# A change to a kernel

A Trainium2 kernel in raw Bass for eight cores. Each change is traced through the code before it is run; then its result is given, and at the end why.

## The kernel

This version passes the check below. Parts that the changes do not touch are left out, as marked.

~~~python
import concourse.bass as bass
from concourse import mybir
from contextlib import ExitStack
FP32, FP16, FP8 = mybir.dt.float32, mybir.dt.float16, mybir.dt.float8e5
ALU, ACT, AX = mybir.AluOpType, mybir.ActivationFunctionType, mybir.AxisListType
CORES = 8
WS = 8
NP = WS * WS
NW = 8
PX = NW * NP
NQ = PX // 128
STEPS = (0, -1, 1)
XB = 4
CB = 2
OB = 2
def qkv_row_order(C, PC):
    rows = [range(0, C), range(2 * C, 2 * C + PC), range(C, 2 * C), range(2 * C + PC, 2 * C + 2 * PC),
            range(2 * C + 2 * PC, 3 * C)]
    return [i for r in rows for i in r]
def metaformer_block_kernel(nc, x_chan, x_pix, conv_rows, dw_taps, matrices, rel_table, out):
    N, C = x_chan.shape[0], x_chan.shape[1]
    HEADS = rel_table.shape[0]
    HD = C // HEADS
    PAIRS = HEADS // 2
    PC = 2 * HD
    KA = C + 1
    CONV = 3 * C
    WIDE = 2 * 128
    DY = 3 * CONV
    E = 128 - C
    KR = 3 * E + 6
    MT = (matrices.shape[1] - 128 - NW // 2 * PC - 7 - NP - C) // (1 + 128 + C)
    HID = MT * 128
    SIDE = 2 * WS - 1
    REL_RUN = (WS - 1) * SIDE + WS
    TILE_M = [C + PC, C + PC, PC]
    ctx = ExitStack()
    with ctx:
        ctx.enter_context(nc.allow_non_contiguous_dma(reason="small weights and the bias table"))
        def sb(name, shape, dt=FP32):
            return ctx.enter_context(nc.sbuf_tensor(name, shape, dt))
        def sem(name):
            return ctx.enter_context(nc.semaphore(name))
        mats = sb("mats", [128, matrices.shape[1]])
        at = 0
        def part(rows, cols):
            nonlocal at
            at += cols
            return mats[0:rows, at - cols:at]
# ... lines 50 to 55 left out
        w2_f = part(128, MT * C)
        eps = sb("eps", [128, 2, NQ])
        rows = sb("rows", [128, 3, C + 11])
        dw_all = sb("dw_all", [KA, 3, DY])
# ... lines 60 to 83 left out
        xc = sb("xc", [C, CB, PX])
        xp = sb("xp", [128, XB, NQ, C])
        ln_st, ln_mv = sb("ln_st", [128, 2, NQ, 6]), sb("ln_mv", [128, 2, NQ, 2])
        ln_var, ln_log, ln_y, ln_ta, ln_tb, ln_r, ln_nb = (
            sb(f"ln_{n}", [128, 2, NQ]) for n in ("var", "log", "y", "ta", "tb", "r", "nb"))
        xn = [sb(f"xn{i}", [128, NQ, C]) for i in (1, 2)]
        x1_pix = sb("x1_pix", [128, NQ, C])
        xa = sb("xa", [128, 2, PX], FP16)
        xb = sb("xb", [128, 2, PX], FP16)
# ... lines 93 to 130 left out
        fb16 = sb("fb16", [C, PX], FP16)
        o_sb = sb("o_sb", [C, OB, PX])
        conv_ps = [ctx.enter_context(nc.psum_tensor(f"conv_ps{j}", [128, PX], FP32)) for j in range(3)]
        turn_ps = ctx.enter_context(nc.psum_tensor("turn_ps", [128, 2, 512], FP32))
        wide_ps = ctx.enter_context(nc.psum_tensor("wide_ps", [128, 3, 512], FP32))
# ... lines 136 to 142 left out
        s_xp = [sem(f"s_xp{i}") for i in range(XB)]
        s_o = [sem(f"s_o{i}") for i in range(OB)]
        s_thirds = [sem(f"s_thirds{i}") for i in range(2)]
        s_kx = [sem(f"s_kx{i}") for i in range(2)]
        s_v = [sem(f"s_v{i}") for i in range(2)]
        names = ("cva cvb cvc qv kv v2 qsq ksq qss kss qkcl qkln qky qkta qktb qkr qn kn "
                 "tq tk qT kT sp p_sp z_sp rz_sp gps g_ch gm_ch gs_ch "
                 "e_ch z_ch rz_ch a_ch aT_ch vps vn ups u0 u1 attps att_sb yps x1 x2ps x2q hps h16 hb16 hq fps f16 "
                 "fb16 out xps1 xh_hi xh_lo xT2 xs2").split()
        names += "st1 st2 mv1 mv2 lnvar lnlog lny lnta lntb lnr lnnb xn1 xn2".split()
        done = {n: sem("s_" + n) for n in names}
        def after(eng, name, unit, per=1):
            if 0 <= unit < N:
                eng.wait_ge(done[name], (unit + 1) * per)
        def after_latest(eng, *steps):
            for step in steps:
                if 0 <= step[1] < N:
                    return after(eng, *step)
        def live(unit):
            return 0 <= unit < N
        LAG = 5
        def after_set(eng, name, u):
            eng.wait_ge(done[name], u + 1)
        def sides(u):
            return slice(0 if live(u) else 1, 2 if live(u - LAG) else 1)
        PARTS = [STEPS[i] + 1 for i in range(3)]
        UPPER_MOVES = 2
        MOVES = 8
        BIAS_MOVES = 3
        THIRDS = 5
        PARTED = HEADS
        def parted(eng, unit):
            if 0 <= unit < N:
                eng.wait_ge(s_kx[unit % 2], 16 * PARTED * (unit // 2 + 1))
        V_PARTS = 2 + NW // 2
        def gathered(eng, unit):
            if 0 <= unit < N:
                eng.wait_ge(s_v[unit % 2], 16 * V_PARTS * (unit // 2 + 1))
        ROW = WS * 2
        def by_pair(ap):
            return ap.rearrange("p (i r m) -> p i r m", r=WS, m=ROW)
        def unpaired(ap):
            return ap.rearrange("p (i n h) -> p i h n", n=NP, h=2)
        def both_heads():
            return wide_ps[0:C, 0:2, :].rearrange("p h (i a n) -> p (h i) a n", a=2, n=NP)
        def by_half(ap):
            return ap.rearrange("p (i h n) -> p i h n", n=NP, h=2)
        def per_window(ap):
            return ap.rearrange("p (w n) -> p w n", n=NP)
        SLOTS = range(-5, N - 3)
        LAST_SLOTS = range(N - 3, N + 2)
        def units(t):
            return t + 5, t + 4, t + 3, t + 2, t + 1, t, t - 1
        def last_units(t):
            return *units(t)[3:], (t - 2 if t > LAST_SLOTS[0] else -1)
        FILLS = 6
        PREPS = 6
        TURNS = 6
        block = ctx.enter_context(nc.Block())
        @block.sync
        def _(sp):
            def load_pix(u):
                if live(u):
                    after(sp, "xn1", u - XB, NQ)
                    sp.dma_start(xp[:, u % XB, :, :], x_pix[u]).then_inc(s_xp[u % XB], 16)
            def load_chan(u):
                if live(u):
                    after(sp, "x1", u - CB)
                    sp.dma_start(xc[:, u % CB, :], x_chan[u]).then_inc(s_xc[u % CB], 16)
            def part_heads(n):
                after(sp, "kn", n)
                after(sp, "sp", n - 2, PAIRS)
                for h in range(HEADS):
                    rows_h = slice(h * HD, (h + 1) * HD)
                    sp.dma_start(kx[rows_h, n % 2, :, h % 2, :], per_window(kn[rows_h, :])).then_inc(s_kx[n % 2], 16)
            def gather_v(n):
                after(sp, "qv", n)
                after(sp, "v2", n)
                after(sp, "kv", n)
                after(sp, "vps", n - 2)
                side = n % 2
                sp.dma_start(v_sb[0:PC, side, :], qv_sb[C:C + PC, side, :]).then_inc(s_v[side], 16)
                for i in range(NW // 2):
                    sp.dma_start(v_sb[2 * PC:C, side, i * 2 * NP:(i + 1) * 2 * NP],
                                 v2_sb[i * PC:(i + 1) * PC, side, :]).then_inc(s_v[side], 16)
                sp.dma_start(v_sb[PC:2 * PC, side, :], kv_sb[C:C + PC, side, :]).then_inc(s_v[side], 16)
            def move_thirds(a):
                after(sp, "xh_hi", a)
                side = a % 2
                sp.dma_start(xa[C:128, side, :], xa[E:2 * E, side, :]).then_inc(s_thirds[side], 16)
                sp.dma_start(xb[C:128, side, :], xa[0:E, side, :]).then_inc(s_thirds[side], 16)
                for dy in STEPS:
                    r0, r1 = max(0, -dy), WS - max(0, dy)
                    sp.dma_start(by_pair(xr[(dy + 1) * E:(dy + 2) * E, side, :])[:, :, r0:r1, :],
                                 by_pair(xa[2 * E:C, side, :])[:, :, r0 + dy:r1 + dy, :]).then_inc(s_thirds[side], 16)
            sp.dma_start(rows[:, :, :], conv_rows).then_inc(s_rows, 16)
            load_pix(0)
            sp.dma_start(dw_all[:, :, :].rearrange("p k o -> p (k o)"),
                         bass.AP(dw_taps.tensor, 0, [[0, KA], [1, 3 * DY]])).then_inc(s_taps, 16)
            load_pix(1)
            for half in range(2):
                for rn in range(WS):
                    p0 = half * NP + rn * WS
                    sp.dma_start(
                        rel_rows[p0:p0 + WS, :, 0:REL_RUN],
                        bass.AP(rel_table.tensor, rn * SIDE,
                                [[1, WS], [SIDE * SIDE, HEADS], [1, REL_RUN]])).then_inc(s_rel, 16)
            for u in range(2, XB):
                load_pix(u)
            sp.wait_ge(s_hi, 3)
            for dst in (conv_a, conv_b):
                sp.dma_start(dst[0:C, :, :], fold_hi[0:C, :, :]).then_inc(s_upper, 16)
            for dy in range(3):
                sp.dma_start(conv_r[3 * E + dy:3 * E + dy + 1, :], fold_hi[C:KA, dy, :]).then_inc(s_w, 16)
            sp.wait_ge(s_lo, 3)
            sp.dma_start(conv_b[C:128, :, :], fold_lo[0:E, :, :]).then_inc(s_w, 16)
            sp.dma_start(conv_a[C:128, :, :], fold_lo[E:2 * E, :, :]).then_inc(s_w, 16)
            for dy in range(3):
                sp.dma_start(conv_r[dy * E:(dy + 1) * E, :], fold_lo[2 * E:C, dy, :]).then_inc(s_w, 16)
            sp.wait_ge(s_fill, FILLS)
            for t in SLOTS:
                b, a, c, n, s, m, g = units(t)
                if live(n):
                    gather_v(n)
                    part_heads(n)
                if live(a):
                    move_thirds(a)
                load_chan(m + CB)
                if live(g):
                    after(sp, "out", g)
                    sp.dma_start(out[g], o_sb[:, g % OB, :]).then_inc(s_o[g % OB], 16)
                if a >= 0:
                    load_pix(a + XB)
            for t in LAST_SLOTS:
                n, s, m, g, f = last_units(t)
                if live(n):
                    gather_v(n)
                    part_heads(n)
                load_chan(m + CB)
                if live(f):
                    after(sp, "out", f)
                    sp.dma_start(out[f], o_sb[:, f % OB, :]).then_inc(s_o[f % OB], 16)
            for b in range(OB):
                sp.wait_ge(s_o[b], 16 * (N // OB))
        @block.scalar
        def _(act):
            act.dma_start(mats[:, :], matrices).then_inc(s_mats, 16)
            nc.scalar.preload_act_table_set("natural_log_exp_and_others")
            def guess(u):
                i = sides(u)
                after_set(act, "lnvar", u)
                nc.scalar.activation(ln_log[:, i, :], ln_var[:, i, :], ACT.Ln).then_inc(done["lnlog"], 1)
                after_set(act, "lnlog", u)
                nc.scalar.activation(ln_y[:, i, :], ln_log[:, i, :], ACT.Exp, scale=-0.5).then_inc(done["lny"], 1)
            act.wait_ge(s_turned, TURNS)
            nc.scalar.activation(wT[:, :], turn_ps[0:KA, 0, 0:CONV], ACT.Copy).then_inc(s_wT, 1)
            act.wait_ge(s_fill, FILLS)
            guess(0)
            for i, dy in enumerate(PARTS):
                act.wait_ge(s_fold, i + 1)
                nc.scalar.activation(fold_hi[:, dy, :], folded[:, dy, :], ACT.Copy).then_inc(s_hi, 1)
            def evacuate(u, j, dst, name, sq_name, sum_name):
                gathered(act, u - 2)
                nc.scalar.activation(by_half(dst[:, u % 2, :]), unpaired(conv_ps[j][:, :]), ACT.Copy,
                                     scale=unscale[:, j:j + 1]).then_inc(done[name], 1)
                after(act, sum_name, u - 1)
                nc.scalar.activation(qk_sq[:, j, :], conv_ps[j][0:C, :], ACT.Square,
                                     scale=unscale[0:C, j:j + 1]).then_inc(done[sq_name], 1)
            def evacuate_v2(c):
                after(act, "cvc", c)
                gathered(act, c - 2)
                nc.scalar.activation(v2_sb[:, c % 2, :].rearrange("p (h n) -> p h n", h=2),
                                     conv_ps[2][:, 0:2 * NP].rearrange("p (n h) -> p h n", h=2), ACT.Copy,
                                     scale=unscale[:, 2:3]).then_inc(done["v2"], 1)
            def spatial_exp(s, r):
                act.wait_ge(done["sp"], s * PAIRS + r + 1)
                nc.scalar.activation(p_sp[:, s % 2, r, :, :, :].rearrange("p w a n -> p (w a n)"), wide_ps[:, r, :],
                                     ACT.Exp).then_inc(done["p_sp"], 1)
            def weighted_v(m):
                after(act, "ups", m)
                nc.scalar.activation(per_window(u_sb), both_heads()[:, :, 0, :], ACT.Copy, scale=row_parity[:, 0:1])\
                   .then_inc(done["u0"], 1)
            def guess_norms(n):
                after(act, "qkcl", n)
                nc.scalar.activation(qk_ln[:, :, :], qk_cl[:, :, :], ACT.Ln).then_inc(done["qkln"], 1)
                after(act, "qkln", n)
                nc.scalar.activation(qk_y[:, :, :], qk_ln[:, :, :], ACT.Exp, scale=-0.5)\
                  .then_inc(done["qky"], 1)
            def spatial_exps(s):
                after(act, "ups", s - 2)
                after(act, "z_sp", s - 2)
                for r in range(PAIRS):
                    spatial_exp(s, r)
            def channel_exp(s):
                after(act, "gs_ch", s)
                nc.scalar.activation(e_ch[:, :, :], gs_ch[:, :, :], ACT.Exp).then_inc(done["e_ch"], 1)
            def attended(m):
                after(act, "attps", m)
                nc.scalar.activation(att_sb[:, :], wide_ps[0:C, 1, :], ACT.Copy).then_inc(done["att_sb"], 1)
            def eight_bits(g, bank):
                after(act, "x2ps", g)
                nc.scalar.activation(x2q[:, :], conv_ps[bank][0:C, :], ACT.Copy, saturate=False)\
                  .then_inc(done["x2q"], 1)
            def hidden_sums(g):
                after(act, "hps", g)
                nc.scalar.activation(h16[:, :, :], wide_ps[:, :, :], ACT.Copy).then_inc(done["h16"], 1)
            def turned_qk(n):
                after(act, "tq", n)
                nc.scalar.activation(qT[:, :, :].rearrange("p a c -> p (a c)"), turn_ps[:, 0, 0:NQ * C],
                                     ACT.Copy).then_inc(done["qT"], 1)
                after(act, "tk", n)
                nc.scalar.activation(kT[:, :, :].rearrange("p a c -> p (a c)"), turn_ps[:, 1, 0:NQ * C],
                                     ACT.Copy).then_inc(done["kT"], 1)
            def hidden_bits(g):
                after(act, "hb16", g, MT)
                nc.scalar.activation(hq[:, :, :], hb16[:, :, :], ACT.Copy, saturate=False)\
                  .then_inc(done["hq"], 1)
            def attended_pixels(m):
                after(act, "xT2", m)
                nc.scalar.activation(x1_pix[:, :, :].rearrange("p j c -> p (j c)"), conv_ps[2][:, 0:NQ * C],
                                     ACT.Copy).then_inc(done["xs2"], 1)
            def network_sums(g, bank):
                after(act, "fps", g)
                after(act, "fb16", g - 1)
                nc.scalar.activation(f16[:, :], bank[0:C, :], ACT.Copy).then_inc(done["f16"], 1)
            for t in SLOTS:
                b, a, c, n, s, m, g = units(t)
                if live(n):
                    after(act, "cvb", n)
                    evacuate(n, 1, kv_sb, "kv", "ksq", "kss")
                if live(c):
                    evacuate_v2(c)
                if live(n):
                    guess_norms(n)
                if live(m):
                    weighted_v(m)
                if live(s):
                    spatial_exps(s)
                if live(s):
                    channel_exp(s)
                if live(a):
                    after(act, "xps1", a)
                    nc.scalar.activation(xa[0:C, a % 2, :], conv_ps[1][0:C, :], ACT.Copy)\
                      .then_inc(done["xh_hi"], 1)
                if a == 0:
                    act.wait_ge(s_lo, 3)
                    for dy in range(3):
                        act.dma_start(conv_r[3 * E + 3 + dy:3 * E + 4 + dy, :], fold_lo[C:KA, dy, :])\
                           .then_inc(s_bias, 16)
                if live(g):
                    eight_bits(g, 2)
                if live(m):
                    attended(m)
                if live(n):
                    turned_qk(n)
                if live(g):
                    hidden_sums(g)
                if live(c):
                    after(act, "cva", c)
                    evacuate(c, 0, qv_sb, "qv", "qsq", "qss")
                if live(m):
                    attended_pixels(m)
                if live(g):
                    hidden_bits(g)
                if live(g):
                    network_sums(g, wide_ps[:, 2, :])
                if b > 0 and (live(b) or live(m)):
                    guess(b)
            for t in LAST_SLOTS:
                n, s, m, g, f = last_units(t)
                if live(n):
                    after(act, "cvb", n)
                    evacuate(n, 1, kv_sb, "kv", "ksq", "kss")
                if live(m):
                    weighted_v(m)
                if live(f):
                    network_sums(f, conv_ps[0])
                if live(n):
                    guess_norms(n)
                if live(s):
                    spatial_exps(s)
                if live(n):
                    turned_qk(n)
                if live(s):
                    channel_exp(s)
                if live(m):
                    attended(m)
                if live(g):
                    eight_bits(g, 1)
                if live(m):
                    attended_pixels(m)
                if live(g):
                    hidden_sums(g)
                if live(m):
                    guess(m + LAG)
                if live(g):
                    hidden_bits(g)
        @block.vector
        def _(dve):
            dve.wait_ge(s_rows, 16)
            for i, cols in enumerate((slice(0, KA), slice(C + 2, C + 11), slice(C + 1, C + 2))):
                last = nc.vector.tensor_reduce(row_max[:, :, i], rows[:, :, cols], AX.X, ALU.max,
                                               apply_absolute_value=True)
            last.then_inc(s_prep, 1)
            dve.wait_ge(s_prep, 1)
            nc.vector.tensor_tensor(row_scale[:, :], row_max[:, :, 0], row_max[:, :, 1], ALU.mult)\
              .then_inc(s_prep, 1)
            dve.wait_ge(s_prep, 2)
            nc.vector.tensor_tensor(row_scale[:, :], row_scale[:, :], row_max[:, :, 2], ALU.add)\
              .then_inc(s_prep, 1)
            dve.wait_ge(s_prep, 3)
# ... lines 454 to 467 left out
            def statistics(i, u, src):
                for j in range(NQ):
                    nc.vector.bn_stats(ln_st[:, i - 1, j, :], src(j)).then_inc(done[f"st{i}"], 1)
                after(dve, f"st{i}", u, NQ)
                for j in range(NQ):
                    nc.vector.bn_aggr(ln_mv[:, i - 1, j, :], ln_st[:, i - 1, j, :]).then_inc(done[f"mv{i}"], 1)
            def variances(u):
                i = sides(u)
                after(dve, "mv1", u, NQ)
                after(dve, "mv2", u - LAG, NQ)
                nc.vector.tensor_tensor(ln_var[:, i, :], ln_mv[:, i, :, 1], eps[:, i, :], ALU.add)\
                  .then_inc(done["lnvar"], 1)
            def refine(u, step):
                i = sides(u)
                if step == 0:
                    after_set(dve, "lny", u)
                    nc.vector.scalar_tensor_tensor(ln_ta[:, i, :], ln_y[:, i, :], -0.5, ln_y[:, i, :],
                                                   ALU.mult, ALU.mult).then_inc(done["lnta"], 1)
                if step == 1:
                    after_set(dve, "lnta", u)
                    nc.vector.tensor_tensor(ln_tb[:, i, :], ln_var[:, i, :], ln_ta[:, i, :], ALU.mult)\
                      .then_inc(done["lntb"], 1)
                if step == 2:
                    after_set(dve, "lntb", u)
                    after(dve, "xn1", u - 1, NQ)
                    after(dve, "xn2", u - 1 - LAG, NQ)
                    nc.vector.scalar_tensor_tensor(ln_r[:, i, :], ln_tb[:, i, :], 1.5, ln_y[:, i, :],
                                                   ALU.add, ALU.mult).then_inc(done["lnr"], 1)
                if step == 3:
                    after_set(dve, "lnr", u)
                    nc.vector.scalar_tensor_tensor(ln_nb[:, i, :], ln_mv[:, i, :, 0], -1.0, ln_r[:, i, :],
                                                   ALU.mult, ALU.mult).then_inc(done["lnnb"], 1)
            def sum_squares(n, half, sq_name, name):
                after(dve, sq_name, n)
                nc.vector.tensor_reduce(qk_ss[:, half, :].rearrange("p (i h) -> p i h", h=2),
                                        unpaired(qk_sq[:, half, :]), AX.X, ALU.add).then_inc(done[name], 1)
            def refine_all(u):
                for step in range(4):
                    refine(u + LAG, step)
            def refine_norms(u, step):
                if step == 0:
                    after(dve, "qky", u)
                    nc.vector.scalar_tensor_tensor(qk_ta[:, :, :], qk_y[:, :, :], -0.5, qk_y[:, :, :],
                                                   ALU.mult, ALU.mult).then_inc(done["qkta"], 1)
                if step == 1:
                    after(dve, "qkta", u)
                    nc.vector.tensor_tensor(qk_tb[:, :, :], qk_ta[:, :, :], qk_cl[:, :, :], ALU.mult)\
                      .then_inc(done["qktb"], 1)
                if step == 2:
                    after(dve, "qktb", u)
                    nc.vector.scalar_tensor_tensor(qk_r[:, :, :], qk_tb[:, :, :], 1.5, qk_y[:, :, :],
                                                   ALU.add, ALU.mult).then_inc(done["qkr"], 1)
            def unit_norm(n, j, dst, src, name):
                nc.vector.tensor_tensor(per_window(dst), per_window(src[0:C, n % 2, :]),
                                        qk_r[:, j, :].unsqueeze(2).to_broadcast([C, NW, NP]),
                                        ALU.mult).then_inc(done[name], 1)
            def fold(i, dy):
                def tiles(ap):
                    return ((ap[:, 0:3 * WIDE], 0, WIDE), (ap[:, 3 * WIDE:DY], WIDE, CONV))
# ... lines 527 to 538 left out
            def lower_half(i, dy):
                dve.wait_ge(s_hi, i + 1)
                nc.vector.tensor_tensor(fold_lo[:, dy, :], folded[:, dy, :], fold_hi[:, dy, :], ALU.subtract)\
                  .then_inc(s_lo, 1)
            def setup_between(b, s):
# ... lines 544 to 586 left out
                if s == 0:
                    dve.wait_ge(s_ffn, 3)
                    dve.wait_ge(s_fill, FILLS)
            def clamp_squares(n):
                after(dve, "kss", n)
                nc.vector.tensor_scalar(qk_cl[:, :, :], qk_ss[:, :, :], 1e-24, None, ALU.max)\
                  .then_inc(done["qkcl"], 1)
            def scale_scores(s):
                after(dve, "gps", s)
                nc.vector.scalar_tensor_tensor(
                    g_ch[:, :, :].rearrange("p (h w) c -> p h (w c)", h=2), turn_ps[0:C, :, 0:NW // 2 * PC],
                    temp_col, head_mask.unsqueeze(1).to_broadcast([C, 2, NW // 2 * PC]),
                    ALU.mult, ALU.add).then_inc(done["g_ch"], 1)
            def channel_max(s):
                after(dve, "g_ch", s)
                nc.vector.tensor_reduce(gm_ch[:, :], g_ch[:, :, :], AX.X, ALU.max).then_inc(done["gm_ch"], 1)
            def norm_q(n):
                after(dve, "sp", n - 2, PAIRS)
                after(dve, "tq", n - 2)
                after(dve, "qkr", n)
                unit_norm(n, 0, qn[:, n % 2, :], qv_sb, "qn")
            def norm_k(n):
                after(dve, "tk", n - 1)
                parted(dve, n - 1)
                unit_norm(n, 1, kn[:, :], kv_sb, "kn")
            def shift_scores(s):
                after(dve, "gm_ch", s)
                nc.vector.tensor_tensor(gs_ch[:, :, :], g_ch[:, :, :],
                                        gm_ch[:, :].unsqueeze(2).to_broadcast([C, NW, PC]),
                                        ALU.subtract).then_inc(done["gs_ch"], 1)
            def channel_sums(s):
                after(dve, "e_ch", s)
                nc.vector.tensor_reduce(z_ch[:, :], e_ch[:, :, :], AX.X, ALU.add).then_inc(done["z_ch"], 1)
            def channel_inverse(s):
                after(dve, "z_ch", s)
                nc.vector.reciprocal(rz_ch[:, :], z_ch[:, :]).then_inc(done["rz_ch"], 1)
            def channel_weights(s):
                after(dve, "rz_ch", s)
                nc.vector.tensor_tensor(a_ch[:, :, :], e_ch[:, :, :],
                                        rz_ch[:, :].unsqueeze(2).to_broadcast([C, NW, PC]),
                                        ALU.mult).then_inc(done["a_ch"], 1)
            def add_input(m):
                after(dve, "yps", m)
                dve.wait_ge(s_xc[m % CB], 16 * (m // CB + 1))
                after(dve, "out", m - 2)
                nc.vector.scalar_tensor_tensor(x1[:, m % 2, :], conv_ps[2][0:C, :], proj_bias,
                                               xc[:, m % CB, :], ALU.add, ALU.add).then_inc(done["x1"], 1)
            def hidden_bias(g):
                after(dve, "h16", g)
                for j in range(MT):
                    nc.vector.tensor_scalar(hb16[:, j, :], h16[:, j, :], b1_f[:, j:j + 1], 0.0,
                                            ALU.add, ALU.max).then_inc(done["hb16"], 1)
            def spatial_sums(s):
                after(dve, "p_sp", s, PAIRS)
                nc.vector.tensor_reduce(z_sp[:, :, :, :].rearrange("p r w a -> p (r w a)"),
                                        p_sp[:, s % 2, :, :, :, :].rearrange("p r w a n -> p (r w a) n"), AX.X, ALU.add)\
                  .then_inc(done["z_sp"], 1)
            def turn_weights(s):
                after(dve, "a_ch", s)
                for r in range(PAIRS):
                    ch = slice(r * PC, (r + 1) * PC)
                    nc.vector.transpose(aT_ch[ch, s % 2, :, ch], a_ch[ch, :, :]).then_inc(done["aT_ch"], 1)
            def spatial_inverse(s):
                after(dve, "z_sp", s)
                nc.vector.reciprocal(rz_sp[:, :, :, :], z_sp[:, :, :, :].rearrange("p r w a -> p w r a"))\
                  .then_inc(done["rz_sp"], 1)
            def statistics_2(m):
                after(dve, "xs2", m)
                statistics(2, m, lambda j: x1_pix[:, j, :])
            def divide_v(s):
                after(dve, "rz_sp", s)
                after(dve, "vps", s)
                nc.vector.tensor_tensor(
                    vn[:, :, :].rearrange("p w (h d) -> p (w h) d", d=HD),
                    turn_ps[:, 0, 0:NQ * C].rearrange("p (h d) -> p h d", d=HD),
                    rz_sp[:, :, :, :].rearrange("p w r a -> p (w r a)").unsqueeze(2)
                    .to_broadcast([128, NW // 2 * HEADS, HD]), ALU.mult).then_inc(done["vn"], 1)
            def second_heads(m):
                after(dve, "u0", m)
                nc.vector.scalar_tensor_tensor(per_window(u_sb), both_heads()[:, :, 1, :], row_parity[:, 1:2],
                                               per_window(u_sb), ALU.mult, ALU.add).then_inc(done["u1"], 1)
            def network_bias(g):
                after(dve, "f16", g)
                after(dve, "out", g - 1)
                nc.vector.tensor_scalar(fb16[:, :], f16[:, :], b2_f[:, 0:1], None, ALU.add)\
                  .then_inc(done["fb16"], 1)
            for t in SLOTS:
                b, a, c, n, s, m, g = units(t)
                if live(n):
                    sum_squares(n, 0, "qsq", "qss")
                    sum_squares(n, 1, "ksq", "kss")
                    clamp_squares(n)
                if a > 0 and (live(a) or live(g)):
                    for step in range(4):
                        refine(a, step)
                if live(n):
                    refine_norms(n, 0)
                    refine_norms(n, 1)
                if live(m):
                    second_heads(m)
                if live(n):
                    refine_norms(n, 2)
                if live(s):
                    scale_scores(s)
                    channel_max(s)
                if live(n):
                    norm_q(n)
                if live(s):
                    shift_scores(s)
                if live(n):
                    norm_k(n)
                if live(b):
                    dve.wait_ge(s_xp[b % XB], 16 * (b // XB + 1))
                    statistics(1, b, lambda j: xp[:, b % XB, j, :])
                if live(s):
                    channel_sums(s)
                    channel_inverse(s)
                if live(a):
                    after(dve, "xh_hi", a)
                    nc.vector.tensor_tensor(xb[0:C, a % 2, :], conv_ps[1][0:C, :], xa[0:C, a % 2, :],
                                            ALU.subtract).then_inc(done["xh_lo"], 1)
                if live(s):
                    channel_weights(s)
                    spatial_sums(s)
                if live(m):
                    add_input(m)
                if live(g):
                    hidden_bias(g)
                if live(s):
                    turn_weights(s)
                setup_between(b, s)
                if live(s):
                    spatial_inverse(s)
                if live(m):
                    statistics_2(m)
                if b > 0 and (live(b) or live(m)):
                    variances(b)
                if live(s):
                    divide_v(s)
                if live(g):
                    network_bias(g)
            for t in LAST_SLOTS:
                n, s, m, g, f = last_units(t)
                if live(n):
                    sum_squares(n, 0, "qsq", "qss")
                if live(n):
                    refine_all(g)
                if live(n):
                    sum_squares(n, 1, "ksq", "kss")
                    clamp_squares(n)
                if live(s):
                    scale_scores(s)
# ... lines 739 to 744 left out
                    channel_max(s)
                if live(n):
                    norm_k(n)
                if live(f):
                    network_bias(f)
                if live(m):
                    second_heads(m)
                if live(s):
                    shift_scores(s)
                    channel_sums(s)
                if live(s):
                    channel_inverse(s)
                    channel_weights(s)
                    spatial_sums(s)
                    turn_weights(s)
                if live(m):
                    add_input(m)
                if live(s):
                    spatial_inverse(s)
                    divide_v(s)
                if live(m):
                    statistics_2(m)
                    variances(m + LAG)
                if live(g):
                    hidden_bias(g)
                if live(m):
                    refine_all(m)
        @block.gpsimd
        def _(pool):
            fills = ((b_scaled[:, :, :], 0.0), (eps[:, 0, :], 1e-6), (eps[:, 1, :], 1e-5),
                     (xr[0:3 * E, :, :], 0.0), (kx[:, :, :, :, :], 0.0), (aT_ch[:, :, :, :], 0.0))
            for i, (dst, value) in enumerate(fills):
                nc.gpsimd.memset(dst, value).then_inc(s_fill, 1)
                pool.wait_ge(s_fill, i + 1)
            def normalise(i, u, src):
                after_set(pool, "lnnb", u if i == 1 else u + LAG)
                for j in range(NQ):
                    nc.gpsimd.tensor_scalar(xn[i - 1][:, j, :], src(j), ln_r[:, i - 1, j:j + 1],
                                            ln_nb[:, i - 1, j:j + 1], ALU.mult, ALU.add).then_inc(done[f"xn{i}"], 1)
            def add_residual(g):
                after(pool, "fb16", g)
                if g >= OB:
                    pool.wait_ge(s_o[g % OB], 16 * (g // OB))
                nc.gpsimd.tensor_tensor(o_sb[:, g % OB, :], x1[:, g % 2, :], fb16[:, :], ALU.add)\
                  .then_inc(done["out"], 1)
            for t in SLOTS:
                b, a, c, n, s, m, g = units(t)
                if live(g):
                    normalise(2, g, lambda j: x1_pix[:, j, :])
                if live(a):
                    after(pool, "xps1", a - 1)
                    normalise(1, a, lambda j: xp[:, a % XB, j, :])
                if live(g):
                    add_residual(g)
            for t in LAST_SLOTS:
                n, s, m, g, f = last_units(t)
                if live(n):
                    normalise(2, g, lambda j: x1_pix[:, j, :])
                if live(f):
                    add_residual(f)
                if live(m):
                    after(pool, "x2ps", g)
                    normalise(2, m, lambda j: x1_pix[:, j, :])
        @block.tensor
        def _(pe):
            mm = nc.tensor.matmul
            pe.wait_ge(s_mats, 16)
            pe.wait_ge(s_prep, PREPS)
            for i, src in enumerate((w_scaled, b_scaled)):
                for j, rows_j in enumerate(TILE_M):
                    o0 = j * TILE_M[0]
                    nc.tensor.transpose(turn_ps[0:KA, i, o0:o0 + rows_j], src[0:rows_j, j, :],
                                        ident[0:rows_j, 0:rows_j]).then_inc(s_turned, 1)
            def conv(c, j, first, last):
                def cols(dx):
                    return slice((dx + 1) * WIDE + j * 128, (dx + 1) * WIDE + (j + 1) * 128)
                for k in range(first, last + 1):
                    dy, dx = (STEPS[k // 3], STEPS[k % 3]) if k < 9 else (0, STEPS[k - 9])
                    r0, r1, c0, c1 = max(0, -dy), WS - max(0, dy), max(0, -dx), WS - max(0, dx)
                    def grid(ap, dr, dc):
                        return by_pair(ap)[:, :, r0 + dr:r1 + dr, (c0 + dc) * 2:(c1 + dc) * 2]
                    dst = grid(conv_ps[j][:, :], 0, 0)
                    def shifted(x):
                        return grid(x[:, c % 2, :], dy, dx)
                    if k < 9:
                        mm(dst, conv_a[:, dy + 1, cols(dx)], shifted(xa), start=(k == 0), stop=False)
                        mm(dst, conv_b[:, dy + 1, cols(dx)], shifted(xb), start=False, stop=False)
                    else:
                        step = mm(dst, conv_r[:, cols(dx)], shifted(xr), start=False, stop=(k == 11))
                if last == 11:
                    step.then_inc(done[("cva", "cvb")[j]], 1)
            def conv2(c):
                for k in range(12):
                    dy, dx = (STEPS[k // 3], STEPS[k % 3]) if k < 9 else (0, STEPS[k - 9])
                    r0, r1, c0, c1 = max(0, -dy), WS - max(0, dy), max(0, -dx), WS - max(0, dx)
                    cols = slice(3 * WIDE + (dx + 1) * PC, 3 * WIDE + (dx + 2) * PC)
                    if k < 9:
                        both = ((conv_a[:, dy + 1, cols], xa), (conv_b[:, dy + 1, cols], xb))
                    else:
                        both = ((conv_r[:, cols], xr),)
                    for w, x in both:
                        for i in range(NW // 2):
                            def grid(ap, dr, dc):
                                rows = ap.rearrange("p (r m) -> p r m", m=ROW)
                                return rows[:, r0 + dr:r1 + dr, (c0 + dc) * 2:(c1 + dc) * 2]
                            last = mm(grid(conv_ps[2][i * PC:(i + 1) * PC, 0:2 * NP], 0, 0), w,
                                      grid(x[:, c % 2, i * 2 * NP:(i + 1) * 2 * NP], dy, dx),
                                      start=(k == 0 and x is xa), stop=(k == 11))
                last.then_inc(done["cvc"], 1)
            def to_pixels(dst, src):
                for j in range(NQ):
                    last = nc.tensor.transpose(dst[:, j * C:(j + 1) * C], src[:, j * 128:(j + 1) * 128],
                                               ident[0:C, 0:C])
                return last
            def to_channels(dst, src):
                for j in range(NQ):
                    last = nc.tensor.transpose(dst[:, j * 128:(j + 1) * 128], src[:, j, :], ident)
                return last
            def scores(s):
                for w in range(NW):
                    half, col = w % 2 * NP, w // 2 * 2 * NP
                    for r in range(PAIRS):
                        ch = slice(r * PC, (r + 1) * PC)
                        last = mm(wide_ps[half:half + NP, r, col:col + 2 * NP], qn[ch, s % 2, w * NP:(w + 1) * NP],
                                  kx[ch, s % 2, w, :, :].rearrange("p a n -> p (a n)"),
                                  start=False, stop=(w >= NW - 2))
                        if w == NW - 1:
                            last.then_inc(done["sp"], 1)
            def biases(s):
                if s == 0:
                    pe.wait_ge(s_rel16, 1)
                for r in range(PAIRS):
                    mm(wide_ps[:, r, :].rearrange("p (w n) -> p w n", n=2 * NP),
                       fold16[:, :, :].rearrange("p h n -> p (h n)"),
                       rel_both[:, 2 * r:2 * r + 2, :].rearrange("p a n -> p (a n)").unsqueeze(1)
                       .to_broadcast([128, NW // 2, 2 * NP]), start=True, stop=False)
            def weigh_v(m):
                after(pe, "vn", m)
                after_latest(pe, ("h16", m - 2), ("p_sp", m, PAIRS))
                for w in range(NW // 2):
                    for r in range(PAIRS):
                        for h in range(2):
                            px = slice(h * NP, (h + 1) * NP)
                            last = mm(wide_ps[r * PC:(r + 1) * PC, h, w * 2 * NP:(w + 1) * 2 * NP],
                                      vn[px, w, r * PC:(r + 1) * PC],
                                      p_sp[px, m % 2, r, w, :, :].rearrange("p a n -> p (a n)"),
                                      start=True, stop=True)
                last.then_inc(done["ups"], 1)
            def channel_scores(s):
                after_latest(pe, ("qsq", s + 1), ("kT", s))
                for i in range(NW // 2):
                    for h in range(2):
                        p = slice(h * NP, (h + 1) * NP)
                        for r in range(PAIRS):
                            ch = slice(r * PC, (r + 1) * PC)
                            last = mm(turn_ps[ch, h, i * PC:(i + 1) * PC], qT[p, i, ch], kT[p, i, ch],
                                      start=True, stop=True)
                last.then_inc(done["gps"], 1)
            def spatial_scores(s):
                after(pe, "u1", s - 1)
                biases(s)
                parted(pe, s)
                after(pe, "qn", s)
                scores(s)
            def weigh_channels(m):
                if live(m + 1):
                    pe.wait_ge(done["p_sp"], (m + 1) * PAIRS + 2)
                after(pe, "u1", m)
                after(pe, "aT_ch", m, PAIRS)
                for i in range(NW):
                    w = i % (NW // 2) * 2 + i // (NW // 2)
                    last = mm(wide_ps[0:C, 1, w * NP:(w + 1) * NP], aT_ch[:, m % 2, i, :],
                              u_sb[:, i * NP:(i + 1) * NP], start=True, stop=True)
                last.then_inc(done["attps"], 1)
            def turn_normalised(g, bank):
                if not live(g + 5):
                    after(pe, "xn2", g, NQ)
                after(pe, "v2", g + 4)
                if bank == 1:
                    after(pe, "ksq", g + 3)
                to_channels(conv_ps[bank][0:C, :], xn[1]).then_inc(done["x2ps"], 1)
            def hidden_layer(g):
                after(pe, "x2q", g)
                after(pe, "att_sb", g + 1)
                if g == 0:
                    pe.wait_ge(s_ffn, 2)
                for j in range(MT):
                    last = mm(wide_ps[:, j, :], w1T[:, j * 128:(j + 1) * 128], x2q[:, :], start=True, stop=True)
                last.then_inc(done["hps"], 1)
            def project(m):
                if not live(m - 1) or not live(m + 3):
                    after(pe, "att_sb", m)
                    after(pe, "v2", m + 3)
                mm(conv_ps[2][0:C, :], projT, att_sb[:, :], start=True, stop=True).then_inc(done["yps"], 1)
            def turn_qk(n):
                after(pe, "kn", n)
                after(pe, "g_ch", n - 1)
                to_pixels(turn_ps[:, 0, :], qn[:, n % 2, :]).then_inc(done["tq"], 1)
                to_pixels(turn_ps[:, 1, :], kn).then_inc(done["tk"], 1)
            def turn_attended(m):
                after(pe, "x1", m)
                to_pixels(conv_ps[2], x1[:, m % 2, :]).then_inc(done["xT2"], 1)
            def output_layer(g, bank):
                after(pe, "hq", g)
                for j in range(MT):
                    last = mm(bank[0:C, :], w2T[:, j * C:(j + 1) * C], hq[:, j, :],
                              start=(j == 0), stop=(j == MT - 1))
                last.then_inc(done["fps"], 1)
            def turn_v(s):
                after(pe, "kT", s + 1)
                if not live(s + 1):
                    after(pe, "g_ch", s)
                gathered(pe, s)
                to_pixels(turn_ps[:, 0, :], v_sb[:, s % 2, :]).then_inc(done["vps"], 1)
            for t in SLOTS:
                b, a, c, n, s, m, g = units(t)
                if live(c):
                    if c == 0:
                        pe.wait_ge(s_edge, 1)
                        pe.wait_ge(s_upper, 16 * UPPER_MOVES)
                        pe.wait_ge(s_w, 16 * MOVES)
                        pe.wait_ge(s_bias, 16 * BIAS_MOVES)
                        after(pe, "xh_lo", c)
                    pe.wait_ge(s_thirds[c % 2], 16 * THIRDS * (c // 2 + 1))
                    after(pe, "xs2", g)
                    conv2(c)
                    after(pe, "qsq", n)
                    conv(c, 0, 0, 4)
                if live(m):
                    weigh_v(m)
                if live(s):
                    channel_scores(s)
                if live(c):
                    conv(c, 0, 5, 8)
                if live(s):
                    spatial_scores(s)
                if live(c):
                    conv(c, 0, 9, 11)
                if live(a):
                    after(pe, "xn1", a, NQ)
                    after(pe, "ksq", n)
                    to_channels(conv_ps[1][0:C, :], xn[0]).then_inc(done["xps1"], 1)
                if live(g):
                    turn_normalised(g, 2)
                if live(m):
                    weigh_channels(m)
                if live(n):
                    turn_qk(n)
                if live(g):
                    hidden_layer(g)
                if live(m):
                    project(m)
                if live(a):
                    after(pe, "xh_lo", a)
                if live(c):
                    conv(c, 1, 0, 2)
                if live(m):
                    turn_attended(m)
                if live(c):
                    conv(c, 1, 3, 8)
                if live(s):
                    turn_v(s)
                if live(g):
                    output_layer(g, wide_ps[:, 2, :])
                if live(c):
                    conv(c, 1, 9, 11)
            for t in LAST_SLOTS:
                n, s, m, g, f = last_units(t)
                if live(m):
                    weigh_v(m)
                if live(f):
                    output_layer(f, conv_ps[0])
                if live(s):
                    channel_scores(s)
                    spatial_scores(s)
                if live(g):
                    turn_normalised(g, 1)
                if live(m):
                    weigh_channels(m)
                if live(n):
                    turn_qk(n)
                if live(s):
                    turn_v(s)
                if live(m):
                    project(m)
                if live(g):
                    hidden_layer(g)
                if live(m):
                    turn_attended(m)
def kernel(x, L0_conv_qkv_w, L0_conv_qkv_b, L0_conv_dw_w, L0_conv_dw_b, L0_conv_proj_w, L0_conv_proj_b,
           L0_conv_temperature, L0_conv_rel_bias_table, L0_ffn_W1, L0_ffn_b1, L0_ffn_W2, L0_ffn_b2):
    import numpy as np
    from concourse.bass_utils import run_bass_kernel_spmd
    x = np.asarray(x)
    _, C, H, Wd = x.shape
    heads = L0_conv_temperature.shape[0]
    hd = C // heads
    pc, hid = 2 * hd, L0_ffn_W1.shape[0]
    mt = hid // 128
    strips = x[0].reshape(C, CORES, H // CORES // WS, WS, Wd // WS // NW, NW, WS)
    strips = strips.transpose(1, 2, 4, 0, 5, 3, 6).reshape(CORES, -1, C, PX)
    by_pair = x[0].reshape(C, CORES, H // CORES // WS, WS, Wd // WS // NW, NW // 2, 2, WS)
    by_pair = by_pair.transpose(1, 2, 4, 0, 5, 3, 7, 6).reshape(CORES, -1, C, NQ, 128)
    by_pixel = by_pair.transpose(0, 1, 4, 3, 2)
    order = qkv_row_order(C, pc)
    by_row = np.concatenate([np.asarray(L0_conv_qkv_w), np.asarray(L0_conv_qkv_b)[:, None],
                             np.asarray(L0_conv_dw_b)[:, None], np.asarray(L0_conv_dw_w).reshape(3 * C, 9)], 1)[order]
# ... lines 1052 to 1080 left out
    args = [nc.dram_tensor(n, a.shape, mybir.dt.from_np(a.dtype), kind="ExternalInput").ap()
            for n, a in per_core[0].items()]
    args.append(nc.dram_tensor("out_0", per_core[0]["x_chan"].shape, FP32, kind="ExternalOutput").ap())
# ... lines 1084 to 1089 left out
~~~

## The check

Each version is built for the chip and then run in the instruction-level simulator with its race detector on. The run must end, and the outputs must be finite and agree with the reference within bounds. A version can fail by a data race, a semaphore race, a deadlock, NaN or inf, wrong values, a read of memory that it has not written, or a refusal by the build. The simulator fills memory that was never written with NaN and refuses most reads of bytes that still belong to an earlier tile. The race detector takes semaphore waits and drains, with what follows from them, as order. Queue order serves between TensorE's matmuls and transposes, except in the row-tile case below; on another engine it does not order a compute instruction's write after an earlier compute instruction's read, whatever the distance. It also counts as data races, when nothing orders them, two engines on one PSUM bank and 32-partition quadrant, reads included; two matmuls from different row tiles of one tiling mode into one bank and quadrant; and two Pool instructions in which different Q7 cores both read or both write the same 16 partitions, the cores being counted from each operand's start partition. A wait on an engine's compute instruction covers its earlier compute instructions. Most reads of SBUF or PSUM bytes last written under another tensor's name are refused, padding included.

## Change 1, to the kernel above

~~~diff
--- before.py
+++ after.py
@@ -268,9 +268,9 @@
                 if live(a):
                     move_thirds(a)
                 load_chan(m + CB)
-                if live(g):
-                    after(sp, "out", g)
-                    sp.dma_start(out[g], o_sb[:, g % OB, :]).then_inc(s_o[g % OB], 16)
+                if live(g - 1):
+                    after(sp, "out", g - 1)
+                    sp.dma_start(out[g - 1], o_sb[:, (g - 1) % OB, :]).then_inc(s_o[(g - 1) % OB], 16)
                 if a >= 0:
                     load_pix(a + XB)
             for t in LAST_SLOTS:
@@ -279,9 +279,9 @@
                     gather_v(n)
                     part_heads(n)
                 load_chan(m + CB)
-                if live(f):
-                    after(sp, "out", f)
-                    sp.dma_start(out[f], o_sb[:, f % OB, :]).then_inc(s_o[f % OB], 16)
+                if live(g - 1):
+                    after(sp, "out", g - 1)
+                    sp.dma_start(out[g - 1], o_sb[:, (g - 1) % OB, :]).then_inc(s_o[(g - 1) % OB], 16)
             for b in range(OB):
                 sp.wait_ge(s_o[b], 16 * (N // OB))
         @block.scalar
@@ -674,11 +674,12 @@
                 b, a, c, n, s, m, g = units(t)
                 if live(n):
                     sum_squares(n, 0, "qsq", "qss")
-                    sum_squares(n, 1, "ksq", "kss")
-                    clamp_squares(n)
                 if a > 0 and (live(a) or live(g)):
                     for step in range(4):
                         refine(a, step)
+                if live(n):
+                    sum_squares(n, 1, "ksq", "kss")
+                    clamp_squares(n)
                 if live(n):
                     refine_norms(n, 0)
                     refine_norms(n, 1)
@@ -789,19 +790,19 @@
                   .then_inc(done["out"], 1)
             for t in SLOTS:
                 b, a, c, n, s, m, g = units(t)
-                if live(g):
-                    normalise(2, g, lambda j: x1_pix[:, j, :])
                 if live(a):
                     after(pool, "xps1", a - 1)
                     normalise(1, a, lambda j: xp[:, a % XB, j, :])
                 if live(g):
-                    add_residual(g)
+                    normalise(2, g, lambda j: x1_pix[:, j, :])
+                if live(g - 1):
+                    add_residual(g - 1)
             for t in LAST_SLOTS:
                 n, s, m, g, f = last_units(t)
                 if live(n):
                     normalise(2, g, lambda j: x1_pix[:, j, :])
-                if live(f):
-                    add_residual(f)
+                if live(g - 1):
+                    add_residual(g - 1)
                 if live(m):
                     after(pool, "x2ps", g)
                     normalise(2, m, lambda j: x1_pix[:, j, :])
~~~

### Trace

1. The diff, hunk by hunk.
- Sync, SLOTS: the store handles unit g-1 instead of g (`o_sb`, `out`, `s_o`, `done["out"]`).
- Sync, LAST_SLOTS: the store handles g-1 instead of f.
- Vector, SLOTS: `sum_squares(n, 1, ...)` and `clamp_squares(n)` move behind the four `refine(a, step)` calls (`qk_ss`, `qk_cl`, `ln_*`).
- Pool, SLOTS: `normalise(1, a)` now precedes `normalise(2, g)`, and `add_residual(g - 1)` replaces `add_residual(g)` (`xn[0]`, `xn[1]`, `o_sb`).
- Pool, LAST_SLOTS: `add_residual(g - 1)` replaces `add_residual(f)`.

2. Are all units stored once, in step with the Pool? In SLOTS, g = t-1, so g-1 = t-2. The first live one is unit 0 at t=2. At the last trip, t=N-4, the unit is N-6. LAST_SLOTS starts at t=N-3 with unit N-5, then N-4, and ends at t=N+1 with N-1. Pool and Sync use the same expression, so `out` increments come in unit order and each `s_o[b]` ends at 16*(N//OB), given an even N. The count holds.

3. Can `o_sb` be overwritten while it is being stored? `add_residual(u)` keeps `pool.wait_ge(s_o[g % OB], 16 * (g // OB))` with its own argument. For u=2 it waits for 16 on `s_o[0]`, the store of unit 0 issued at slot 2. Unit 2 is added at slot 4. For u=3 it is 16 on `s_o[1]`, issued at slot 3. That wait orders the write.

4. Does the later residual cycle with the Vector engine? `add_input(m)` at slot t waits for `after(dve, "out", m - 2)`, which is unit t-2, now issued by the Pool in that same slot. Before it the Pool needs `lnnb` of set a, `xps1` of a-1, and `fb16` of t-2. The Vector engine makes `lnnb` in `refine(a, 3)`, ahead of `add_input`. `xps1(a-1)` is from slot t-1 of PE, and `fb16(t-2)` is from slot t-1 of the Vector queue. `network_bias(g)` waits for out(g-1) = out(t-2), also reachable. At t=N-3, `add_input(N-3)` needs out(N-5). The Pool first runs `normalise(2, N-4)`, whose set N+1 is refined by `refine_all(g)` at the head of that Vector slot. At t=N-2, `network_bias(N-4)` waits for out(N-5), already issued at slot N-3. No cycle.

5. Are `x1` and `fb16` safe with the longer life? `x1[:, m % 2, :]` is rewritten at slot t only after out(t-2), its last reader. The single `fb16` is rewritten only after out(g-1). Both waits are in the printed code.

6. Does moving the Vector block lose anything? `refine(a)` waits for `lny`, `lnta`, `lntb`, `lnr`, `xn1` of a-1 and `xn2` of a-6 = g-1, none of which comes from `ksq`. `clamp_squares` still precedes `refine_norms(n, 0)`, which reads `qk_cl` behind a wait on `qky`. `ksq(n)` is made by ACT at the head of its slot and needs only `cvb(n)`, `gathered(n-2)` and `kss(n-1)`. The move closes.

7. `normalise(2, g)` writes `xn[1]`, last read by `turn_normalised(g-1)`. Formerly the Pool had waited for `fb16(g-1)` in the slot before. Is the write after that read still ordered? The Pool now waits only for `lnnb` of set a. On the Vector queue that increment comes after `network_bias(g-1)`, whose wait is `f16(g-1)`. ACT's `f16` waited for `fps(g-1)`, a PE step behind x2ps(g-1). So the write is ordered after the old read.

8. The other direction: what orders the PE read of `xn[1]` after the new write? The reader is `to_channels(conv_ps[bank][0:C, :], xn[1])`, and its wait is `if not live(g + 5): after(pe, "xn2", g, NQ)`. In SLOTS g+5 = t+4 = a. Whenever a is live the wait is skipped, and the code leans on the earlier `after(pe, "xn1", a, NQ)`.

9. Before the change the Pool issued the four `xn2` writes of g and then the four `xn1` writes of a. A wait on `xn1(a)` therefore covered `xn2(g)`, since a wait on an engine's compute instruction covers its earlier compute instructions. After the change `xn1(a)` comes first. Take t=1: a=5, g=0. PE waits for `xn1` ≥ 24 if NQ is 4 (PX = 512, 512//128 = 4, units 0 to 5), and this is reached before the first write of `xn[1][:, 0, :]` is issued.

10. Could another wait in the slot bring `xn2(g)` to PE? Before the read PE waits for `s_thirds` of c, `xs2(g)`, `qsq(n)`, `vn(m)`, `h16(g-1)` (at t=1 `p_sp(m)` instead), `u1(s-1)`, `s_kx` of s, `qn(s)`, `ksq(n)` and `v2(g+4)` = v2(c). Of the engines behind them, the Vector waits only for `xn2` of u-1-LAG = g-1 in `refine(a, 2)`. The `out` waits reached by then name at most unit g-2 (the one in slot t-1's `add_input` and `network_bias`). `out(g-1)`, even if reached, would serve, as the Pool issues it behind `xn2(g)`; but its waiters `add_input(m)` and `network_bias(g)` come later: `add_input(m)` waits for `yps(m)`, which PE issues after this read. Sync waits on `xn1` only for loads. Nothing reaches it.

11. Which trips are exposed? g ≥ 0 and a < N give t = 1 to N-5. At t=N-4, a=N is not live and the explicit `xn2` wait returns; LAST_SLOTS has it too. N comes from `x_chan.shape[0]`, not printed as a number. The exposed range is empty only if N ≤ 5, where the special `live(g + 5)` test would have no purpose.

12. Does `x1_pix` suffer too? ACT's `attended_pixels(m)` overwrites it behind `xT2(m)`. PE reaches `xT2(m)` without knowing `xn2(g)` from its own read. But `turn_attended` waits for `x1(m)`, and `add_input(m)` waits for out(m-2) = out(g-1), issued behind `normalise(2, g)`. That pair is ordered, so only the `xn[1]` read is open.

13. Weighing. Stores, residual ring, Vector reorder and deadlock checks close. The transposes of `xn[1]` in `turn_normalised` race with the Pool's writes of the same unit, first at slot 1, on every schedule as far as ordering is concerned. In time the Pool probably finishes first, so values may look right. NaN or a never-written read is possible at slot 1 only if PE overtakes it. The forecast is a data race on `xn[1]` between Pool and PE.

Verdict before the run: it fails with a data race (chance of passing: 4 in 100).

### Result

The version failed with a data race.

~~~text
RaceCondition: Single-core race (core 0)
READ(xn2) without proper synchronization with prior op WRITE(xn2) which is Pool instruction #35, but this READ is only synchronized with Pool instructions through #34.
Prior Instruction I-11265 :  PL TensorScalarPtr out=[dt.float32@xn2_set:[[384, 128], [1, 96]]] in=[dt.float32@x1_pix_set:[[384, 128], [1, 96]], dt.float32@ln_r_set+4:[[8, 128], [1, 1]], dt.float32@ln_nb_set+4:[[8, 128], [1, 1]]] op0=AluOpType.mult reverse0=False op1=AluOpType.add reverse1=False apply_transpose=False is_tensor_scalar_addr=False is_scalar_tensor_tensor=False is_tensor_tensor_scan=False negate_second_output=False  update:S[s_xn2]++1
Current Instruction I-13076 :  PE Matmult out=[dt.float32@conv_ps2_set:[[512, 96], [1, 128]]] in=[dt.float32@mats_set:[[1098, 128], [1, 128]], dt.float32@xn2_set:[[384, 128], [1, 96]]] start_tensor_calc=True stop_tensor_calc=True is_transpose=True tile_size=(128, 128) tile_position=(0, 0) 
~~~

## Trying a fix

Steps 8 to 10 found it. `ln_r_set+4` marks `normalise(2, 0)`, j=0, as Pool #35; #34 is the last `xn1` write of unit 5. PE's read into `conv_ps2` waits only for `xn1`, so `turn_normalised` needs its `xn2` wait on every trip.

~~~diff
--- before.py
+++ after.py
@@ -919,6 +919,5 @@
                 last.then_inc(done["attps"], 1)
             def turn_normalised(g, bank):
-                if not live(g + 5):
-                    after(pe, "xn2", g, NQ)
+                after(pe, "xn2", g, NQ)
                 after(pe, "v2", g + 4)
                 if bank == 1:
~~~

PE now waits for all four `xn2` writes before it reads `xn[1]`. The Pool issues them right behind `xn1(a)`, on the same `lnnb` set, so no cycle arises. The wait also carries the Pool's `x1_pix` reads through `xT2(m)` to `attended_pixels(m)`. That matters at t=1, where `out(m - 2)` names no live unit and step 12's argument gives no order. A hidden fault could remain in other cover formerly lent by `xn1` or `out`, but the traced ones close. Chance of passing: 91 in 100.

The patched version passed the check.

The run passed, so the data race is gone and no fault that the check reports is left; the patched version was not run on a chip. The patch cures the fault and keeps every hunk of change 1; PE may no longer transpose unit g before the Pool has normalised it. No hunk was tested alone. The cause's "waits only for `xn1`" is false: `after(pe, "v2", g + 4)` and others stand there too, but none brings `xn2(g)`. Its naming of #34 is inferred, as the printed lines count 30 Pool instructions up to there.

## Why change 1 failed

The rule, from the check's text: a wait on an engine's compute instruction covers its earlier compute instructions, not its later ones.

Before the change the Pool ran `normalise(2, g, ...)` ahead of `normalise(1, a, ...)`, so `after(pe, "xn1", a, NQ)` protected the read of `xn[1]` and the skip was sound.

A chip can be harmed too: the Trainium skill's page "Trainium Architecture — The Big Picture" says engines run in parallel and synchronise only through semaphores, so TensorE may read unwritten or previous-unit values. How often it would is not run.

The trace in hindsight. Steps 8 and 9 decided it and hold: the skipped wait, g + 5 = a, and the reversed Pool order. The 24 recounts as 6·4, and row 384 = 4·96 in the message confirms NQ=4. The exposed range t = 1 to N-5 also recounts.

Step 7 is false in "The Pool now waits only for `lnnb` of set a": before that write the Pool also passes `after(pool, "xps1", a - 1)`. The ordering conclusion stands, through `network_bias(g-1)` and `f16(g-1)`.

Step 6 is false in one clause: `refine_norms(n, 0)` reads only `qk_y`. `qk_cl` is read in step 1 of `refine_norms`, which `clamp_squares` still precedes, so the move still closes.

Step 12 is false at slot 1. There m=1, so `after(dve, "out", m - 2)` names unit -1 and waits for nothing. In the failing version no printed wait then orders ACT's `attended_pixels(1)`, which overwrites `x1_pix`, after the Pool's `normalise(2, 0)`, which reads it. From slot 2 on the wait on `out(g-1)` exists and the step holds. The message does not report this second pair. In the patched version the `xn2` wait orders it, since `xT2(1)` comes later on TensorE.

Step 10 leaves one waiter on `out(g-1)` out of its list: Sync's `after(sp, "out", g - 1)` in the same slot. Behind it in that slot Sync issues only the store and `load_pix(a + XB)`, and nothing that TensorE waits for before the read depends on either, so the conclusion stands. The result agrees with step 10 that no indirect wait reaches the read. The patched version keeps the late residual and store, so those add no fault for the check. Step 13's remark that the Pool probably finishes first remains a guess, not run. No deciding step rested on left-out lines.

To carry over. When two groups of writes on one engine are swapped, find each consumer that waits only on the formerly later group. A conditionally skipped wait such as `if not live(g + 5)` may depend on that order.
